# A change to a kernel

A Trainium2 kernel in raw Bass. Each change is traced through the code before it is run; then its result is given, and at the end why.

## The inputs

From the reference program:

~~~python
kernel_name = 'mk_seq_postln_d4_jaxref_r8_89b6f9'
~~~

The reference program's inputs, by name, type and shape:

~~~text
L0_attn_x: float32 [8, 512, 128]
L0_attn_W_disp: float32 [128, 256]
L0_attn_W_val: float32 [128, 128]
L0_attn_rel_pos_emb: float32 [64, 16]
L0_attn_W_strain: float32 [16, 16]
L0_attn_W_pos: float32 [16, 16]
L0_attn_W_bond: float32 [16, 1]
L0_attn_W_dmg: float32 [16, 16]
L0_attn_b_dmg: float32 [16]
L0_attn_W_dmg_out: float32 [16, 1]
L0_attn_b_dmg_out: float32 [1]
L0_attn_W_cproj: float32 [128, 128]
L0_ffn_Wr: float32 [128, 8]
L0_ffn_Wg: float32 [8, 128, 64]
L0_ffn_Wu: float32 [8, 128, 64]
L0_ffn_Wd: float32 [8, 64, 128]
L0_ffn_Sg: float32 [128, 128]
L0_ffn_Su: float32 [128, 128]
L0_ffn_Sd: float32 [128, 128]
L0_ffn_expert_bias: float32 [8]
L1_attn_w_qkv: float32 [128, 384]
L1_attn_w_out: float32 [128, 128]
L1_attn_b_out: float32 [128]
L1_ffn_gate_w: float32 [8, 128]
L1_ffn_experts_gate_up: float32 [8, 352, 128]
L1_ffn_experts_down: float32 [8, 128, 176]
L1_ffn_shared_gate_w: float32 [352, 128]
L1_ffn_shared_up_w: float32 [352, 128]
L1_ffn_shared_down_w: float32 [128, 352]
L1_ffn_shared_expert_gate_w: float32 [1, 128]
L2_attn_W_q: float32 [128, 128]
L2_attn_W_k: float32 [128, 128]
L2_attn_W_v: float32 [128, 128]
L2_ffn_gate_w: float32 [32, 128]
L2_ffn_w1: float32 [32, 128, 96]
L2_ffn_w3: float32 [32, 128, 96]
L2_ffn_w2: float32 [32, 96, 128]
L2_ffn_e_bias: float32 [32]
L3_attn_Wq: float32 [128, 128]
L3_attn_Wk: float32 [128, 128]
L3_attn_Wv: float32 [128, 128]
L3_attn_Wo: float32 [128, 128]
L3_attn_lambda_q1: float32 [4]
L3_attn_lambda_k1: float32 [4]
L3_attn_lambda_q2: float32 [4]
L3_attn_lambda_k2: float32 [4]
L3_attn_subln_g: float32 [8]
L3_ffn_wqkv: float32 [2, 128, 1536]
L3_ffn_q_scale: float32 [2, 64]
L3_ffn_k_scale: float32 [2, 64]
L3_ffn_wo: float32 [2, 512, 128]
L3_ffn_ln_g: float32 [2, 128]
L3_ffn_ln_b: float32 [2, 128]
L3_ffn_w1: float32 [2, 128, 682]
L3_ffn_b1: float32 [2, 682]
L3_ffn_w2: float32 [2, 341, 128]
L3_ffn_b2: float32 [2, 128]
~~~

## The kernel

This version passes the check below. Parts that the changes do not touch are left out, as marked.

~~~python
import math
from contextlib import ExitStack
import numpy as np
import concourse.bass as bass
from concourse import mybir
F32 = mybir.dt.float32
BF16 = mybir.dt.bfloat16
ALU = mybir.AluOpType
ACT = mybir.ActivationFunctionType
AX = mybir.AxisListType.X
P = 128
NB = 8
T = 512
TT = T // P
NTOK = NB * T // P
# ... lines 16 to 18 left out
class Signals:
    def __init__(self, sem, per, ahead=0):
        self.sem, self.per, self.ahead = sem, per, ahead
    def at(self, turn, n):
        if n < 0:
            turn, n = turn - 1, n + self.per
        return turn * self.per + n + self.ahead
class Stage:
# ... lines 27 to 31 left out
        for sem in Stage.CLEARED:
            self.nc.release_semaphore(sem)
        Stage.CLEARED = list(self.sems)
        for sem in self.sems:
            self.nc.gpsimd.sem_clear(sem)
    def sb(self, name, shape, dt=F32):
        return self.ctx.enter_context(self.nc.sbuf_tensor(name, shape, dt))
    def sem(self, name):
        self.sems.append(self.nc.alloc_semaphore(name))
        return self.sems[-1]
    def sig(self, name, per, ahead=0):
        return Signals(self.sem(name), per, ahead)
def layernorm(nc, tag, X, Y, PS, C, following):
    with ExitStack() as ctx:
# ... lines 46 to 56 left out
        spread = s.sem(f"{tag}_spread")
        block = ctx.enter_context(nc.Block())
        @block.sync
        def _(sp):
            if following:
                C["load"](sp, following)
        @block.tensor
        def _(pe):
            def mean(b):
                pe.matmul(PS[:, b, :], C["inv_d"], Y[:, b, :], start=True, stop=True).then_inc(mean_ready, 1)
            def variance(b):
                pe.wait_ge(squared, b + 1)
                for tt in range(TT):
                    n = b * TT + tt
                    mm = pe.matmul(PS[:, 0, n:n + 1], X[:, b, bass.ts(tt, P)], C["inv_d"][:, 0:1],
                                   start=True, stop=True)
                if b == NB - 1:
                    mm.then_inc(var_ready, 1)
            for b in range(LEAD):
                mean(b)
            for b in range(LEAD, NB):
                mean(b)
                variance(b - LEAD)
            for b in range(NB - LEAD, NB):
                variance(b)
            pe.wait_ge(rstd_ready, 1)
            for n in range(NTOK):
                mm = pe.matmul(PS[:, n // TT, bass.ts(n % TT, P)], rstd[:, n:n + 1].to_broadcast([P, P]),
                               C["ident"], start=True, stop=True)
                if n % TT == TT - 1:
                    mm.then_inc(spread, 1)
        @block.vector
        def _(dve):
            with dve.Fori(0, NB) as b:
                dve.wait_ge(mean_ready, b + 1)
                dve.tensor_tensor(Y[:, b, :], Y[:, b, :], PS[:, b, :], ALU.subtract).then_inc(centred, 1)
            dve.wait_ge(var_ready, 1)
            dve.tensor_scalar(std[:, :], PS[:, 0, 0:NTOK], 1e-5, None, ALU.add).then_inc(eps_added, 1)
            dve.wait_ge(std_ready, 1)
            dve.reciprocal(rstd[:, :], std[:, :]).then_inc(rstd_ready, 1)
            with dve.Fori(0, NB) as b:
                dve.wait_ge(spread, b + 1)
                dve.tensor_tensor(X[:, b, :], Y[:, b, :], PS[:, b, :], ALU.mult)
        @block.scalar
        def _(act):
            with act.Fori(0, NB) as b:
                act.wait_ge(centred, b + 1)
# ... lines 104 to 293 stand in the diff
    SW = 64 if causal else 32
    HG = P // SW
    NG = 8
    NO = NG * HG // 4
    MR = 6 * D
    NU = TT * HG
    NPR = HG // 2
    STEPS = NG * TT
    EARLY = 2
    STRIPS_AFTER = {0: (2,), 1: (3,), 2: (4,), 3: (5,), 4: (6,), 5: (7,)}
    FIRST_FILL = 2
    NP = 1 if causal else 2
    with ExitStack() as ctx:
# ... lines 307 to 333 left out
        parts_ready = s.sig(f"{tag}_parts_ready", 1)
        spread = s.sig(f"{tag}_spread", 2 * NG)
# ... lines 336 to 356 left out
        block = ctx.enter_context(nc.Block())
# ... lines 358 to 377 left out
        def _(pool):
            pool.memset(neg_max[:, :, :, :], 0.0).then_inc(set_up, 1)
            pool.memset(v_aug[:, :, :, :], 0.0).then_inc(set_up, 1)
            pool.wait_ge(set_up, 2)
            pool.memset(v_aug[:, :, :, 8:9], 1.0).then_inc(set_up, 1)
        @block.tensor
        def _(pe):
# ... lines 385 to 433 left out
            def fill_strips(b, g):
                bank = 0 if g < EARLY else 6
                pe.wait_ge(parts_ready.sem, parts_ready.at(b, 1))
# ... lines 437 to 444 left out
                for n in range(2):
# ... lines 446 to 449 left out
                    mm.then_inc(spread.sem, 1)
# ... lines 451 to 461 left out
            def body(b, before, after):
# ... lines 463 to 486 left out
                for g in range(NG):
                    for st in range(TT):
                        ahead = g + 2 < NG
# ... lines 490 to 528 left out
        def _(act):
            C["weights"](act, tag)
            if not causal:
                act.wait_ge(lam_in, 1)
                act.activation(lam[:, 2:4], lam[:, 0:2], ACT.Exp).then_inc(lam_exp, 1)
            def copy_x(b):
                act.activation(xs[:, :], X[:, b, :], ACT.Copy).then_inc(xs_ready.sem, 1)
            def keep_strips(b, g):
                bank = 0 if g < EARLY else 6
                if g >= EARLY:
                    act.wait_ge(spread.sem, spread.at(b, 2 * g + 1))
                    act.activation(q_str[:, g, :], PS[:, bank, :], ACT.Copy).then_inc(q_kept.sem, 1)
                act.wait_ge(spread.sem, spread.at(b, 2 * g + 2))
# ... lines 542 to 550 left out
            def body(b, before, after):
# ... lines 552 to 555 left out
                for g in range(NG):
                    for st in range(TT):
                        n = T - first_query(st)
                        step = g * TT + st
                        if step >= 3:
                            act.wait_ge(pv_done.sem, pv_done.at(b, step - 2))
                        for pr in range(NPR):
# ... lines 563 to 565 left out
                            act.activation(probs[:, step % 3, 2 * pr:2 * pr + 2, 0:n], PS[:, bank:bank + 2, 0:n],
                                           ACT.Exp).then_inc(exped.sem, 1)
# ... lines 568 to 583 left out
        def _(dve):
            dve.sem_inc(done.sem, 1)
            C["weights"](dve, tag)
            if not causal:
                for n in range(2):
                    dve.tensor_tensor(sq[:, 4 * n:4 * n + 4], W["lam_q"][:, 4 * n:4 * n + 4],
                                      W["lam_k"][:, 4 * n:4 * n + 4], ALU.mult).then_inc(lam_step, 1)
# ... lines 591 to 594 left out
                dve.tensor_tensor(lam[:, 4:5], lam[:, 3:4], lam[:, 2:3], ALU.subtract).then_inc(lam_step, 1)
# ... lines 596 to 609 left out
            def negate(b, g, before=None):
                rows = neg_max[:, g % 2, :, :].rearrange("p t (j w) -> p t j w", w=SW)
# ... lines 612 to 617 left out
                dve.tensor_scalar(rows[:, :, :, MR], m, -1.0, None, ALU.mult).then_inc(max_step.sem, 1)
# ... lines 619 to 626 left out
                dve.tensor_copy(rows[:, :, :, MR + 1], mx_rest[:, :, :]).then_inc(max_step.sem, 1)
# ... lines 628 to 635 left out
            def make_qk(b, n, before):
                dve.wait_ge(qk_ready.sem, qk_ready.at(b, n + 1))
                if n == 0 and before is not None:
                    dve.wait_ge(parts_ready.sem, parts_ready.at(before, 1))
# ... lines 640 to 649 left out
            def split(b, before):
# ... lines 651 to 656 left out
                if before is not None:
                    dve.wait_ge(spread.sem, spread.at(before, 2 * NG))
# ... lines 659 to 665 left out
                dve.tensor_tensor(qk_parts[:, 2, :, :], qk[:, :, :], qk_parts[:, 1, :, :], ALU.subtract)\
                   .then_inc(parts_ready.sem, 1)
# ... lines 668 to 694 left out
            def add_x(b):
                dve.wait_ge(projected.sem, projected.at(b, 1))
                if causal:
                    y = dve.scalar_tensor_tensor(Y[:, b, :], PS[:, 3, :], W["b_out"], X[:, b, :], ALU.add, ALU.add)
                else:
                    y = dve.tensor_tensor(Y[:, b, :], PS[:, 3, :], X[:, b, :], ALU.add)
                y.then_inc(done.sem, 1)
# ... lines 702 to 751 left out
def attn3(nc, tag, X, Y, PS, C, W, scratch):
    NG, HG, MR = 8, 4, 24
    PAIRS, UNITS, STEPS = 64, 128, 32
    RING = 4
    with ExitStack() as ctx:
# ... lines 757 to 760 left out
        parts = s.sb(f"{tag}_parts", [P, 2, 3, T], BF16)
# ... lines 762 to 787 left out
        parts_ready = s.sig(f"{tag}_parts_ready", 1)
        parts_out = s.sig(f"{tag}_parts_out", 16)
        loaded = [s.sig(f"{tag}_loaded{half}", 48 * 16) for half in range(2)]
# ... lines 791 to 815 left out
        block = ctx.enter_context(nc.Block())
# ... lines 817 to 832 left out
        def bank_of(what, after, in_tail=False):
            units = []
# ... lines 835 to 847 left out
        def _(sp):
            sp.wait_ge(strips_set, 5)
            for b in range(NB):
                sp.wait_ge(v_ready.sem, v_ready.at(b, 0))
                sp.dma_start(xs[:, :], X[:, b, :]).then_inc(xs_ready.sem, 16)
                sp.wait_ge(parts_ready.sem, parts_ready.at(b, 1))
                for half in range(2):
                    sp.wait_ge(loaded[half].sem, loaded[half].at(b, 0))
                sp.dma_start(scratch.rearrange("(p c) -> p c", p=P), parts[:, :, :, :].rearrange("p n i t -> p (n i t)"))                  .then_inc(parts_out.sem, 16)
                sp.wait_ge(parts_out.sem, parts_out.at(b, 16))
                for half in range(2):
                    if b > 1:
                        sp.wait_ge(shifted.sem, shifted.at(b - 2, UNITS))
                    for n, tile in enumerate((q_str, k_str)):
                        for term, part in enumerate(TERMS):
                            for j in range(HG):
                                first = 32 * j + 4 * term
                                at = ((32 * j + 4 * half) * 2 + n) * 3 + part[n]
                                src = bass.AP(tensor=scratch.tensor, offset=scratch.offset + at * T,
                                              ap=[[8 * 6 * T, 4], [6 * T, 4], [1, T]])
                                sp.dma_start(tile[first:first + 4, b % 2, 4 * half:4 * half + 4, :], src)                                  .then_inc(loaded[half].sem, 16)
        @block.gpsimd
        def _(pool):
# ... lines 871 to 890 left out
            def split_max(b, g):
                rows = neg_max[:, g % 2, :, :].rearrange("p t (j w) -> p t j w", w=32)
# ... lines 893 to 905 left out
            def body(b, before, after, turn):
                for g in range(NG):
                    if g == 1 and after is not None:
                        split(after)
                    at, ahead = later(b, after, g)
# ... lines 911 to 918 left out
        def _(pe):
# ... lines 920 to 950 left out
            def pv(b, g, st):
                step = 4 * g + st
# ... lines 953 to 961 left out
            def turn_max(b, g):
                pe.wait_ge(neg_ready.sem, neg_ready.at(b, g + 1))
                bank = pair(q_max_ready, b, g + 1)
                turned = PS[:, bank, 0:T // 2].bitcast(BF16)
# ... lines 966 to 985 left out
            def sums(b):
# ... lines 987 to 998 left out
            def body(b, before, after, turn):
# ... lines 1000 to 1002 left out
                for g in range(NG):
                    at, ahead = later(b, after, g)
# ... lines 1005 to 1059 left out
        def _(act):
# ... lines 1061 to 1087 left out
            def body(b, before, after, turn):
                for g in range(NG):
                    for st in range(TT):
                        step = 4 * g + st
# ... lines 1092 to 1117 left out
        def _(dve):
# ... lines 1119 to 1164 left out
            def add_x(b, bank):
                dve.wait_ge(projected.sem, projected.at(b, 1))
                dve.tensor_tensor(Y[:, b, :], PS[:, bank, :], X[:, b, :], ALU.add).then_inc(done.sem, 1)
            units = [0]
# ... lines 1169 to 1171 left out
            def body(b, before, after, turn):
                if before is not None:
                    units[0] = 0
                for g in range(NG):
                    at, ahead = later(b, after, g)
# ... lines 1177 to 1223 left out
def attn0(nc, tag, X, Y, PS, C, W, scratch):
# ... lines 1225 to 1231 left out
    with ExitStack() as ctx:
# ... lines 1233 to 1246 left out
        tot = s.sb(f"{tag}_tot", [P, TT, 16])
        rtot = s.sb(f"{tag}_rtot", [P, TT, 16])
# ... lines 1249 to 1273 left out
        turned = s.sig(f"{tag}_turned", 2 * TT)
# ... lines 1275 to 1290 left out
        block = ctx.enter_context(nc.Block())
# ... lines 1292 to 1353 left out
        def _(pool):
# ... lines 1355 to 1361 left out
            def damage(n):
# ... lines 1363 to 1365 left out
                part = [row.ap[0][0], row.ap[0][1]]
# ... lines 1367 to 1378 left out
        def _(pe):
# ... lines 1380 to 1433 left out
            def products(b, i):
# ... lines 1435 to 1438 left out
                for hh in range(4):
                    h = 4 * quad + hh
                    for half in range(2):
                        rows = slice(64 * half, 64 * half + 64)
# ... lines 1443 to 1512 left out
        def _(act):
# ... lines 1514 to 1546 left out
        def _(dve):
# ... lines 1548 to 1591 left out
            def sums(b, tt):
# ... lines 1593 to 1690 left out
def attn2(nc, tag, X, Y, PS, C, W):
    with ExitStack() as ctx:
# ... lines 1693 to 1708 left out
        spread = s.sig(f"{tag}_spread", 1)
# ... lines 1710 to 1713 left out
        block = ctx.enter_context(nc.Block())
        @block.tensor
        def _(pe):
            C["weights"](pe, tag)
            with pe.Fori(0, NB) as b:
                pe.wait_ge(done.sem, done.at(b, 0))
                for n, name in enumerate(("q", "k", "v")):
                    mm = pe.matmul(PS[:, n, :], W[name], X[:, b, :], start=True, stop=True)
                mm.then_inc(projected.sem, 1)
                for n in range(2):
                    pe.wait_ge(squared.sem, squared.at(b, n + 1))
                    for t in range(TT):
                        mm = pe.matmul(PS[:, 3, 4 * n + t:4 * n + t + 1], sq[:, n, bass.ts(t, P)],
                                       W["ones"][:, 0:1], start=True, stop=True)
                mm.then_inc(summed.sem, 1)
                pe.wait_ge(rnorm_ready.sem, rnorm_ready.at(b, 1))
                for n in range(2):
                    for t in range(TT):
                        col = 4 * n + t
                        mm = pe.matmul(PS[:, 4 + n, bass.ts(t, P)], rnorm[:, col:col + 1].to_broadcast([P, P]),
                                       C["ident"], start=True, stop=True)
                mm.then_inc(spread.sem, 1)
        @block.scalar
        def _(act):
            with act.Fori(0, NB) as b:
                act.wait_ge(done.sem, done.at(b, 0))
                act.wait_ge(projected.sem, projected.at(b, 1))
                for n in range(2):
                    act.activation(sq[:, n, :], PS[:, n, :], ACT.Square).then_inc(squared.sem, 1)
                act.activation(v_sb[:, :], PS[:, 2, :], ACT.Copy).then_inc(copied.sem, 1)
                act.activation(q_sb[:, :], PS[:, 0, :], ACT.Copy).then_inc(copied.sem, 1)
                act.wait_ge(summed.sem, summed.at(b, 1))
                act.activation(norm[:, :], PS[:, 3, 0:8], ACT.Sqrt).then_inc(norm_ready.sem, 1)
        @block.vector
        def _(dve):
# ... lines 1749 to 1771 left out
def local_ffn(nc, tag, X, Y, PS, C, W):
    HID_T = 3
    LAYERS, HALVES, TILES = 2, 2 * TT, 8
# ... lines 1775 to 1778 left out
    with ExitStack() as ctx:
# ... lines 1780 to 1791 left out
        tot = s.sb(f"{tag}_tot", [P, 2, 4])
# ... lines 1793 to 1825 left out
        turned = s.sig(f"{tag}_turned", HALVES)
        turned_kept = s.sig(f"{tag}_turned_kept", HALVES)
# ... lines 1828 to 1846 left out
        block = ctx.enter_context(nc.Block())
# ... lines 1848 to 1884 left out
        def _(sp):
# ... lines 1886 to 1931 left out
        def _(pool):
# ... lines 1933 to 1939 left out
            def normalise(u, n):
                g = u * HALVES + n
                pool.wait_ge(inverted.sem, inverted.at(u, n + 1))
                pool.tensor_tensor(probs[:, g % 2, :, :], probs[:, g % 2, :, :],
                                   inv_tot[:, g % 2, :].rearrange("p (h o) -> p h o", o=1).to_broadcast([P, 4, P]),
                                   ALU.mult).then_inc(normed.sem, 1)
# ... lines 1946 to 1958 left out
        def _(pe):
# ... lines 1960 to 1979 left out
            def scores(u, n):
# ... lines 1981 to 1986 left out
                for odd in range(2):
                    for blk in range(2):
                        rows = slice(64 * blk, 64 * blk + 64)
                        pe.matmul(PS[rows, odd, 256 * side:256 * side + 256], C["ident_bf"][:, rows],
                                  W["mask_first" if tt == 0 else "mask"], start=True, stop=False)
                for i in range(2):
                    pair = 2 * side + i
                    for blk in range(2):
                        for odd in range(2):
                            rows = slice(64 * odd, 64 * odd + 64)
                            first = tt * P + 64 * blk
# ... lines 1998 to 2001 left out
            def turn(u, n):
                g = u * HALVES + n
                pe.wait_ge(normed.sem, normed.at(u, n + 1))
                before = half_before(u, n, 1)
                if before:
                    pe.wait_ge(turned_kept.sem, turned_kept.at(before[0], before[1] + 1))
                for i in range(4):
                    mm = pe.transpose(PS[:, 2, bass.ts(i, P)], probs[:, g % 2, i, :], C["ident"])
                mm.then_inc(turned.sem, 1)
            def products(u, n):
                tt, side = n // 2, n % 2
                g, gv = u * HALVES + n, u * TT + tt
                pe.wait_ge(turned_kept.sem, turned_kept.at(u, n + 1))
# ... lines 2015 to 2020 left out
                for i in range(2):
                    for blk in range(2):
                        for odd in range(2):
                            hd = 2 * (2 * side + i) + odd
                            at = v_even[:, gv % 2, bass.ts(hd, 64)] if blk == 0 else v[:, gv % 3, bass.ts(hd, 64)]
                            first = 256 * side + P * i + 64 * blk
# ... lines 2027 to 2030 left out
            def make_v(u, tt):
# ... lines 2032 to 2034 left out
                pe.matmul(bank, h[:, u % 3, bass.ts(tt, P)], w(u, "v"), start=True, stop=True).then_inc(v_made.sem, 1)
# ... lines 2036 to 2049 left out
            def gate(u, i):
# ... lines 2051 to 2095 left out
        def _(act):
            act.preload_act_table_set("natural_log_exp_and_others")
            C["weights"](act, tag)
            def invert_norm(u, m):
# ... lines 2100 to 2103 left out
                act.activation(bank, bank, ACT.Exp, scale=-0.5).then_inc(rnorm_ready.sem, 1)
# ... lines 2105 to 2111 left out
            def exps(u, n):
# ... lines 2113 to 2115 left out
                if before:
                    act.wait_ge(turned.sem, turned.at(before[0], before[1] + 1))
                    act.wait_ge(inverted.sem, inverted.at(before[0], before[1] + 1))
                for i in range(4):
                    first = 256 * side + P * (i % 2)
# ... lines 2121 to 2136 left out
            def invert_std(u):
# ... lines 2138 to 2141 left out
                act.activation(bank, bank, ACT.Exp, scale=-0.5).then_inc(rstd_ready.sem, 1)
# ... lines 2143 to 2169 left out
        def _(dve):
# ... lines 2171 to 2181 left out
            def cross(u, m):
# ... lines 2183 to 2187 left out
                dve.scalar_tensor_tensor(crossed[:, g % 2, :], PS[:, 4 + m % 2, :], factor(u, m), tab,
                                         ALU.mult, ALU.mult).then_inc(crossed_ready.sem, 1)
            def keep_straight(u, m):
# ... lines 2191 to 2195 left out
                dve.scalar_tensor_tensor(straight[:, g % 3, :], PS[:, 4 + m % 2, :], factor(u, m), tab,
                                         ALU.mult, ALU.mult).then_inc(straight_ready.sem, 1)
# ... lines 2198 to 2215 left out
            def invert(u, n):
# ... lines 2217 to 2221 left out
                dve.reciprocal(inv_tot[:, g % 2, :], tot[:, g % 2, :]).then_inc(inverted.sem, 1)
            def keep_turned(u, n):
                g = u * HALVES + n
                dve.wait_ge(turned.sem, turned.at(u, n + 1))
# ... lines 2226 to 2228 left out
                dve.tensor_copy(probs_t[:, g % 2, :, :].rearrange("p h i -> p (h i)"), PS[:, 2, :])\
                   .then_inc(turned_kept.sem, 1)
# ... lines 2231 to 2250 left out
            def normalise_mid(u):
# ... lines 2252 to 2255 left out
                dve.scalar_tensor_tensor(hn[:, :], centre[:, :], w(u, "ln_g"), PS[:, bank_of[u, "var"], :],
                                         ALU.mult, ALU.mult).then_inc(hn_ready.sem, 1)
# ... lines 2258 to 2265 left out
            def add_ffn(u):
# ... lines 2267 to 2275 left out
                else:
                    dve.sem_inc(done.sem, 1)
# ... lines 2278 to 2301 left out
                    if half_at(period, n, -2):
                        keep_o(*half_at(period, n, -2))
                    if due(period, n, 6) is not None:
                        normalise_mid(due(period, n, 6))
class Pack:
    def __init__(self):
        self.items, self.cols = [], 0
    def add(self, name, array):
        self.items.append((name, array, self.cols))
        self.cols += array.shape[1]
    def data(self, dtype):
        out = np.zeros((P, self.cols), dtype)
# ... lines 2314 to 2326 stand in the diff
    return out.reshape(nt, P, w.shape[1]).transpose(1, 0, 2).reshape(P, -1)
def padded(w, cols):
    out = np.zeros((w.shape[0], cols), w.dtype)
    out[:, :w.shape[1]] = w
    return out
def lay_out(a, bf):
    fs, bs = {}, {}
    def stage(name):
        fs[name], bs[name] = Pack(), Pack()
        return fs[name], bs[name]
    f, h = stage("const")
    f.add("inv_d", np.full((P, P), 1.0 / P, np.float32))
    f.add("ident", np.eye(P, dtype=np.float32))
    f.add("eps", np.full((P, 1), 1e-5, np.float32))
    h.add("ident_bf", np.eye(P).astype(bf))
    f, h = stage("m0")
    E, D, F = a["L0_ffn_Wg"].shape
    nt = (E * F + 128) // P
    f.add("router", a["L0_ffn_Wr"])
    f.add("bias", np.tile(a["L0_ffn_expert_bias"], (P, 1)))
# ... lines 2347 to 2353 stand in the diff
    SI = a["L1_ffn_shared_gate_w"].shape[0]
    nt = -(-(E * I + SI) // P)
    f.add("router", np.concatenate([a["L1_ffn_gate_w"], a["L1_ffn_shared_expert_gate_w"]], 0).T)
    f.add("gate", padded(np.concatenate([gu[:, :I].reshape(-1, P), a["L1_ffn_shared_gate_w"]], 0).T, nt * P))
# ... lines 2358 to 2364 stand in the diff
    f.add("router", a["L2_ffn_gate_w"].T)
    f.add("bias", np.tile(a["L2_ffn_e_bias"], (P, 1)))
# ... lines 2367 to 2373 stand in the diff
    out = np.zeros((P, 2, 3, len(heads), P), bf)
    for g, hs in enumerate(heads):
        for j, h in enumerate(hs):
            for term, parts in enumerate(TERMS):
                for e in range(D):
                    for n in range(2):
                        out[h * D + e, n, parts[n], g, j * SW + term * D + e] = 1
    return out.reshape(P, -1)
def attn_common(f, h, D, SW, heads, bf):
    ones, strip = np.zeros((2, P, P // SW), np.float32)
    for j in range(P // SW):
        ones[j * SW + 6 * D:j * SW + 6 * D + 3, j] = 1
# ... lines 2386 to 2388 left out
    h.add("strips", strips(heads, D, SW, bf))
    picks(f)
def picks(f):
    pick_o, pick_sum = np.zeros((P, 32), np.float32), np.zeros((P, 32), np.float32)
# ... lines 2393 to 2398 left out
def more_layout(a, bf, stage):
# ... lines 2400 to 2406 left out
    attn_common(f, h, 8, 64, [[2 * g, 2 * g + 1] for g in range(8)], bf)
    mask = np.where(np.arange(P)[None, :] > np.arange(P)[:, None], -1e10, 0.0)
# ... lines 2409 to 2417 left out
    rows = np.arange(P).reshape(4, 4, 8).transpose(1, 0, 2).reshape(P)
# ... lines 2419 to 2436 left out
def rest_layout(a, bf, stage):
# ... lines 2438 to 2443 left out
    for l in range(2):
# ... lines 2445 to 2452 left out
        hid = a["L3_ffn_w2"].shape[1]
# ... lines 2454 to 2504 left out
def build(nc, x_d, out_d, f_d, b_d, fs, bs, stages):
    Stage.CLEARED = []
    with ExitStack() as top:
        X = top.enter_context(nc.sbuf_tensor("X", [P, NB, T], F32))
        Y = top.enter_context(nc.sbuf_tensor("Y", [P, NB, T], F32))
        PS = top.enter_context(nc.psum_tensor("PS", [P, NB, T], F32))
        x_loaded = top.enter_context(nc.semaphore("x_loaded"))
        stored = top.enter_context(nc.semaphore("stored"))
        def load(eng, name):
            wf, wb, sem, _ = bufs[name]
# ... lines 2515 to 2519 left out
        def hold(ctx, name):
            wf = ctx.enter_context(nc.sbuf_tensor(f"w_{name}", [P, fs[name].cols], F32))
            wb = ctx.enter_context(nc.sbuf_tensor(f"wb_{name}", [P, max(bs[name].cols, 1)], BF16))
            sem = top.enter_context(nc.semaphore(f"{name}_weights"))
# ... lines 2524 to 2527 left out
        scratch = nc.dram_tensor("scratch", (TT * 16 * 2 * 64 * P,), F32, kind="Internal").ap()
        strip_scratch = nc.dram_tensor("strip_scratch", (P * 6 * T,), BF16, kind="Internal").ap()
        first, last = stages
        bufs = {}
        C = dict(hold(top, "const"), weights=weights, load=load)
        names = ("a0", "m0", "a1", "m1", "a2", "m2", "a3", "f3")
        held = ExitStack()
        views = hold(held, names[first])
        with ExitStack() as ctx:
            block = ctx.enter_context(nc.Block())
            @block.sync
            def _(sp):
                sp.dma_start(X[:, :, :], x_d.rearrange("p (b t) -> p b t", b=NB)).then_inc(x_loaded, 16)
                load(sp, "const")
                load(sp, names[first])
                sp.wait_ge(x_loaded, 16)
# ... lines 2544 to 2554 stand in the diff
        for n in range(first, last + 1):
            stage_of[names[n]](views)
            held.close()
            following = names[n + 1] if n < last else None
            if following:
                views = hold(held, following)
            layernorm(nc, f"ln{n}", X, Y, PS, C, following)
        with ExitStack() as ctx:
            block = ctx.enter_context(nc.Block())
            @block.sync
            def _(sp):
                sp.dma_start(out_d.rearrange("p (b t) -> p b t", b=NB), X[:, :, :]).then_inc(stored, 16)
                sp.wait_ge(stored, 16)
def kernel(**inputs):
# ... lines 2569 to 2571 left out
    bf = ml_dtypes.bfloat16
    a = {k: np.asarray(v) for k, v in inputs.items()}
    x = np.ascontiguousarray(a["L0_attn_x"].reshape(NB * T, P).T)
    fs, bs = lay_out(a, bf)
# ... lines 2576 to 2578 left out
    x_d = nc.dram_tensor("x_dram", x.shape, F32, kind="ExternalInput").ap()
    for name in fs:
        arrays[f"{name}_f_dram"] = fs[name].data(np.float32)
        f_d[name] = nc.dram_tensor(f"{name}_f_dram", (P, fs[name].cols), F32, kind="ExternalInput").ap()
        if bs[name].cols:
            arrays[f"{name}_b_dram"] = bs[name].data(bf)
            b_d[name] = nc.dram_tensor(f"{name}_b_dram", (P, bs[name].cols), BF16, kind="ExternalInput").ap()
    out_d = nc.dram_tensor("out_dram", (P, NB * T), F32, kind="ExternalOutput").ap()
# ... lines 2587 to 2589 left out
~~~

## The check

Each version is built for the chip and then run in the instruction-level simulator with its race detector on. The run must end, and the outputs must be finite and agree with the reference within bounds. A version can fail by a data race, a semaphore race, a deadlock, NaN or inf, wrong values, a read of memory that it has not written, or a refusal by the build. The simulator fills memory that was never written with NaN and refuses most reads of bytes that still belong to an earlier tile.

## Change 1, to the kernel above

~~~diff
--- before.py
+++ after.py
@@ -104,190 +104,241 @@
                 act.activation(X[:, b, :], Y[:, b, :], ACT.Square).then_inc(squared, 1)
             act.wait_ge(eps_added, 1)
             act.activation(std[:, :], std[:, :], ACT.Sqrt).then_inc(std_ready, 1)
-def moe(nc, tag, X, Y, PS, C, W, kind, E, K, NT):
-    EW = E + (1 if kind in ("top_softmax", "softmax_top") else 0)
+def moe(nc, tag, X, Y, PS, C, W, kind, E, K, sizes, chunks, ring, lead, scratch):
+    units = [e for e, n in enumerate(sizes) for _ in range(n)]
+    NT = -(-len(units) // P)
+    EW = len(sizes) if kind != "top_softmax" else E
     NV = E + 8 - K
     NR = W["router"].shape[1]
     SENT, PICKED = -3e38, 3e38
+    LAG, KEEP = 2, 2
+    TURN = 4 if NT == 5 else 5
+    chunk_of = [c for c, n in enumerate(chunks) for _ in range(n)]
+    NC = len(chunks)
+    def pieces(f):
+        rows = units[f * P:(f + 1) * P]
+        cuts = [0] + [i for i in range(1, len(rows)) if rows[i] != rows[i - 1]] + [len(rows)]
+        return [(a, z, rows[a]) for a, z in zip(cuts, cuts[1:]) if rows[a] < EW]
+    in_chunk = [sum(len(pieces(f)) for f in range(len(chunk_of)) if chunk_of[f] == c) for c in range(NC)]
+    last_of = [sum(chunks[:c + 1]) - 1 for c in range(NC)]
+    by_batch = scratch[0:NB * EW * T].rearrange("(b e t) -> b e t", e=EW, t=T)
     with ExitStack() as ctx:
         s = Stage(nc, ctx)
         vals = s.sb(f"{tag}_vals", [P, NTOK, NV])
-        top = s.sb(f"{tag}_top", [P, NTOK, 8])
-        marked = s.sb(f"{tag}_marked", [P, NTOK, NV])
         score = s.sb(f"{tag}_score", [P, NTOK, NR])
-        wt = s.sb(f"{tag}_wt", [P, NTOK, EW])
         tot = s.sb(f"{tag}_tot", [P, NTOK])
         rtot = s.sb(f"{tag}_rtot", [P, NTOK])
-        parts = s.sb(f"{tag}_parts", [P, NTOK, 96], BF16)
-        partsT = s.sb(f"{tag}_partsT", [96, NB, T], BF16)
+        top = s.sb(f"{tag}_top", [P, TT, 8])
+        marked = s.sb(f"{tag}_marked", [P, TT, NV])
+        wt = s.sb(f"{tag}_wt", [P, 2, TT, EW])
+        sums = s.sb(f"{tag}_sums", [P, 2, TT])
+        rows = s.sb(f"{tag}_rows", [EW, 2, T])
+        spread = s.sb(f"{tag}_spread", [P, ring, NT, T])
         silu = s.sb(f"{tag}_silu", [P, 3, T])
-        prod = s.sb(f"{tag}_prod", [P, T])
+        prod = s.sb(f"{tag}_prod", [P, 2, T])
         hid = s.sb(f"{tag}_hid", [P, 3, T])
+        cleared = s.sem(f"{tag}_cleared")
         logits_ready = s.sem(f"{tag}_logits_ready")
-        step = s.sem(f"{tag}_router_step")
+        step = s.sem(f"{tag}_step")
         exp_in = s.sem(f"{tag}_exp_in")
         exp_out = s.sem(f"{tag}_exp_out")
-        cleared = s.sem(f"{tag}_cleared")
-        parts_ready = s.sem(f"{tag}_parts_ready")
-        turned = s.sem(f"{tag}_turned")
-        turned_kept = s.sem(f"{tag}_turned_kept")
+        wt_ready = s.sig(f"{tag}_wt_ready", 1)
+        turned = s.sig(f"{tag}_turned", 1)
+        rows_kept = s.sig(f"{tag}_rows_kept", 1)
+        written = [s.sig(f"{tag}_written{i}", 16) for i in range(2)]
+        loaded = [[s.sig(f"{tag}_loaded{i}_{c}", in_chunk[c] * 16) for c in range(NC)] for i in range(ring)]
         gate_ready = s.sig(f"{tag}_gate_ready", NT)
         up_ready = s.sig(f"{tag}_up_ready", NT)
         silu_ready = s.sig(f"{tag}_silu_ready", NT)
-        prod_ready = s.sig(f"{tag}_prod_ready", NT, ahead=1)
-        hid_ready = s.sig(f"{tag}_hid_ready", NT, ahead=1)
-        hid_used = s.sig(f"{tag}_hid_used", NT, ahead=1)
-        out_kept = s.sig(f"{tag}_out_kept", 1, ahead=1)
+        prod_ready = s.sig(f"{tag}_prod_ready", NT)
+        hid_ready = s.sig(f"{tag}_hid_ready", NT)
+        hid_used = s.sig(f"{tag}_hid_used", NT)
+        out_kept = s.sig(f"{tag}_out_kept", 1)
         block = ctx.enter_context(nc.Block())
-        LOG = PS[:, 0:2, :].rearrange("p a b -> p (a b)")[:, 0:NTOK * 32].rearrange("p (n e) -> p n e", e=32)
+        LOG = PS[:, 4:6, :].rearrange("p a b -> p (a b)")[:, 0:NTOK * 32].rearrange("p (n e) -> p n e", e=32)
+        TILES = NB * NT
+        @block.sync
+        def _(sp):
+            for b in range(NB):
+                sp.wait_ge(rows_kept.sem, rows_kept.at(b, 1))
+                sp.dma_start(by_batch[b], rows[:, b % 2, :]).then_inc(written[b % 2].sem, 16)
+                sp.wait_ge(written[b % 2].sem, written[b % 2].at(b // 2, 16))
+                for f in range(len(chunk_of)):
+                    c = chunk_of[f]
+                    if b >= ring and (f == 0 or chunk_of[f - 1] != c):
+                        sp.wait_ge(hid_ready.sem, hid_ready.at(b - ring, last_of[c] + 1))
+                    for first, end, e in pieces(f):
+                        sp.dma_start(spread[first:end, b % ring, f, :],
+                                     by_batch[b, e:e + 1, :].to_broadcast([end - first, T]))\
+                          .then_inc(loaded[b % ring][c].sem, 16)
         @block.gpsimd
         def _(pool):
-            pool.memset(parts[:, :, :], 0.0).then_inc(cleared, 1)
             pool.memset(vals[:, :, E:NV], SENT).then_inc(cleared, 1)
+            pool.wait_ge(cleared, 1)
+            if kind == "top_softmax":
+                pool.memset(spread[:, :, NT - 1, :], 1.0).then_inc(cleared, 1)
+            elif len(units) % P:
+                pool.memset(spread[len(units) % P:P, :, NT - 1, :], 0.0).then_inc(cleared, 1)
+            else:
+                pool.sem_inc(cleared, 1)
         @block.tensor
         def _(pe):
-            pe.sem_inc(hid_used.sem, 1)
+            def turn(b):
+                pe.wait_ge(wt_ready.sem, wt_ready.at(b, 1))
+                if b >= 2:
+                    pe.wait_ge(rows_kept.sem, rows_kept.at(b - 2, 1))
+                for t in range(TT):
+                    mm = pe.transpose(PS[0:EW, 4 + b % 2, bass.ts(t, P)], wt[:, b % 2, t, :], C["ident"])
+                mm.then_inc(turned.sem, 1)
+            def enter(b, f):
+                if b * NT + f >= 2:
+                    pe.wait_ge(silu_ready.sem, silu_ready.at(b, f - 1))
+                pe.matmul(PS[:, (b * NT + f) % 2, :], W["gate"][:, bass.ts(f, P)], X[:, b, :],
+                          start=True, stop=True).then_inc(gate_ready.sem, 1)
+                if b * NT + f >= 2:
+                    pe.wait_ge(prod_ready.sem, prod_ready.at(b, f - 1))
+                pe.matmul(PS[:, 2 + (b * NT + f) % 2, :], W["up"][:, bass.ts(f, P)], X[:, b, :],
+                          start=True, stop=True).then_inc(up_ready.sem, 1)
+            def down(g):
+                b, f = divmod(g, NT)
+                pe.wait_ge(hid_ready.sem, hid_ready.at(b, f + 1))
+                if f == 0 and b >= 2:
+                    pe.wait_ge(out_kept.sem, out_kept.at(b - 2, 1))
+                pe.matmul(PS[:, 6 + b % 2, :], W["down"][:, bass.ts(f, P)], hid[:, g % 3, :],
+                          start=(f == 0), stop=(f == NT - 1)).then_inc(hid_used.sem, 1)
             C["weights"](pe, tag)
             for n in range(NTOK):
                 mm = pe.matmul(LOG[:, n, 0:NR], X[:, n // TT, bass.ts(n % TT, P)], W["router"],
                                start=True, stop=True)
             mm.then_inc(logits_ready, 1)
-            pe.wait_ge(parts_ready, 1)
             for b in range(NB):
-                TP = PS[:, b, 0:T // 2].bitcast(BF16)
-                for t in range(TT):
-                    mm = pe.transpose(TP[0:96, bass.ts(t, P)], parts[:, b * TT + t, :], C["ident_bf"])
-                mm.then_inc(turned, 1)
-            pe.wait_ge(turned_kept, NB)
-            def down(b, f):
-                pe.wait_ge(hid_ready.sem, hid_ready.at(b, f + 1))
-                if f == 0:
-                    pe.wait_ge(out_kept.sem, out_kept.at(b, 0))
-                pe.matmul(PS[:, 6, :], W["down"][:, bass.ts(f, P)], hid[:, f % 3, :],
-                          start=(f == 0), stop=(f == NT - 1)).then_inc(hid_used.sem, 1)
-            with pe.Fori(0, NB) as b:
                 for f in range(NT):
-                    if f >= 2:
-                        pe.wait_ge(silu_ready.sem, silu_ready.at(b, f - 1))
-                        pe.wait_ge(hid_ready.sem, hid_ready.at(b, f - 1))
-                    else:
-                        pe.wait_ge(hid_ready.sem, hid_ready.at(b, 0))
-                    pe.matmul(PS[:, f % 2, :], W["gate"][:, bass.ts(f, P)], X[:, b, :],
-                              start=True, stop=True).then_inc(gate_ready.sem, 1)
-                    pe.matmul(PS[:, 2 + f % 2, :], W["up"][:, bass.ts(f, P)], X[:, b, :], start=True, stop=True)
-                    pe.matmul(PS[:, 4 + f % 2, :], W["sel"][:, bass.ts(f, P)], partsT[:, b, :],
-                              start=True, stop=True).then_inc(up_ready.sem, 1)
-                    if f >= 2:
-                        down(b, f - 2)
-                down(b, NT - 2)
-                down(b, NT - 1)
+                    enter(b, f)
+                    if b == 0 and f == 1:
+                        for ahead in range(lead):
+                            turn(ahead)
+                    if b * NT + f >= LAG:
+                        down(b * NT + f - LAG)
+                    if f == TURN and b + lead < NB:
+                        turn(b + lead)
+            for g in range(TILES - LAG, TILES):
+                down(g)
         @block.scalar
         def _(act):
-            if kind == "top_softmax":
-                act.wait_ge(exp_in, 1)
-                act.activation(score[:, :, :], score[:, :, :], ACT.Exp).then_inc(exp_out, 1)
-            elif kind == "softmax_top":
-                act.wait_ge(exp_in, 1)
-                act.activation(score[:, :, :], score[:, :, :], ACT.Exp).then_inc(exp_out, 1)
-            else:
+            def keep_rows(b):
+                act.wait_ge(turned.sem, turned.at(b, 1))
+                if b >= 2:
+                    act.wait_ge(written[b % 2].sem, written[b % 2].at(b // 2 - 1, 16))
+                act.copy(rows[:, b % 2, :], PS[0:EW, 4 + b % 2, :]).then_inc(rows_kept.sem, 1)
+            if kind == "sigmoid_top":
                 act.wait_ge(logits_ready, 1)
                 act.activation(score[:, 0:NTOK // 2, :], LOG[:, 0:NTOK // 2, 0:NR], ACT.Sigmoid)
                 act.activation(score[:, NTOK // 2:, :], LOG[:, NTOK // 2:, 0:NR], ACT.Sigmoid).then_inc(exp_out, 1)
-            with act.Fori(0, NB) as b:
+            else:
+                act.wait_ge(exp_in, 1)
+                act.activation(score[:, :, :], score[:, :, :], ACT.Exp).then_inc(exp_out, 1)
+            for b in range(NB):
                 for f in range(NT):
+                    g = b * NT + f
                     act.wait_ge(gate_ready.sem, gate_ready.at(b, f + 1))
-                    if f >= 3:
+                    if g >= 3:
                         act.wait_ge(prod_ready.sem, prod_ready.at(b, f - 2))
-                    else:
-                        act.wait_ge(prod_ready.sem, prod_ready.at(b, 0))
-                    act.activation(silu[:, f % 3, :], PS[:, f % 2, :], ACT.Silu).then_inc(silu_ready.sem, 1)
+                    act.activation(silu[:, g % 3, :], PS[:, (b * NT + f) % 2, :], ACT.Silu).then_inc(silu_ready.sem, 1)
+                    if b == 0 and f == 1:
+                        for ahead in range(lead):
+                            keep_rows(ahead)
+                    if f == TURN and b + lead < NB:
+                        keep_rows(b + lead)
         @block.vector
         def _(dve):
-            dve.sem_inc(prod_ready.sem, 1)
-            dve.sem_inc(hid_ready.sem, 1)
-            dve.sem_inc(out_kept.sem, 1)
             chain = [0]
             def then(ins):
                 chain[0] += 1
                 ins.then_inc(step, 1)
                 dve.wait_ge(step, chain[0])
-            def over(a, n):
-                return a.rearrange("p (n o) -> p n o", o=1).to_broadcast([P, NTOK, n])
+            def over(a, n, count):
+                return a.rearrange("p (n o) -> p n o", o=1).to_broadcast([P, count, n])
+            def pick(b):
+                for t in range(TT):
+                    m = dve.max(top[:, t, :], vals[:, b * TT + t, 0:E])
+                then(m)
+                then(dve.memset(top[:, :, K:8], SENT))
+            def mark(b):
+                for t in range(TT):
+                    m = dve.match_replace(marked[:, t, :], top[:, t, :], vals[:, b * TT + t, :], PICKED)
+                then(m)
+                then(dve.tensor_scalar(marked[:, :, 0:E], marked[:, :, 0:E], 1e38, None, ALU.is_ge))
+            def weigh(b):
+                mine = bass.ts(b, TT)
+                if b >= 2:
+                    dve.wait_ge(turned.sem, turned.at(b - 2, 1))
+                if kind == "softmax_top":
+                    dve.tensor_tensor(wt[:, b % 2, :, 0:E], vals[:, mine, 0:E], marked[:, :, 0:E], ALU.mult)
+                    dve.tensor_copy(wt[:, b % 2, :, E:EW], score[:, mine, E:EW]).then_inc(wt_ready.sem, 1)
+                else:
+                    then(dve.tensor_tensor(wt[:, b % 2, :, :], score[:, mine, :], marked[:, :, 0:E], ALU.mult))
+                    then(dve.tensor_reduce(sums[:, 0, :], wt[:, b % 2, :, :], AX, ALU.add))
+                    then(dve.reciprocal(sums[:, 1, :], sums[:, 0, :]))
+                    dve.tensor_tensor(wt[:, b % 2, :, :], wt[:, b % 2, :, :], over(sums[:, 1, :], E, TT), ALU.mult)\
+                       .then_inc(wt_ready.sem, 1)
+            def add_x(b):
+                dve.wait_ge(hid_used.sem, hid_used.at(b, NT))
+                dve.tensor_tensor(Y[:, b, :], X[:, b, :], PS[:, 6 + b % 2, :], ALU.add).then_inc(out_kept.sem, 1)
             C["weights"](dve, tag)
-            dve.wait_ge(logits_ready, 1)
+            dve.wait_ge(cleared, 2)
             if kind == "top_softmax":
                 bias = W["bias"].rearrange("p (o e) -> p o e", o=1).to_broadcast([P, NTOK, E])
-                dve.wait_ge(cleared, 2)
+                dve.wait_ge(logits_ready, 1)
                 then(dve.tensor_tensor(vals[:, :, 0:E], LOG[:, :, 0:E], bias, ALU.add))
-                pick_from = vals
+                then(dve.tensor_reduce(tot[:, :], vals[:, :, 0:E], AX, ALU.max))
+                dve.tensor_tensor(score[:, :, :], vals[:, :, 0:E], over(tot[:, :], E, NTOK), ALU.subtract)\
+                   .then_inc(exp_in, 1)
             elif kind == "softmax_top":
+                dve.wait_ge(logits_ready, 1)
                 then(dve.tensor_reduce(tot[:, :], LOG[:, :, 0:E], AX, ALU.max))
-                then(dve.tensor_tensor(score[:, :, 0:E], LOG[:, :, 0:E], over(tot[:, :], E), ALU.subtract))
+                then(dve.tensor_tensor(score[:, :, 0:E], LOG[:, :, 0:E], over(tot[:, :], E, NTOK), ALU.subtract))
                 dve.tensor_scalar(score[:, :, E:E + 1], LOG[:, :, E:E + 1], -1.0, None, ALU.mult).then_inc(exp_in, 1)
                 dve.wait_ge(exp_out, 1)
                 then(dve.tensor_reduce(tot[:, :], score[:, :, 0:E], AX, ALU.add))
                 then(dve.reciprocal(rtot[:, :], tot[:, :]))
-                dve.wait_ge(cleared, 2)
-                then(dve.tensor_tensor(vals[:, :, 0:E], score[:, :, 0:E], over(rtot[:, :], E), ALU.mult))
+                then(dve.tensor_tensor(vals[:, :, 0:E], score[:, :, 0:E], over(rtot[:, :], E, NTOK), ALU.mult))
+                then(dve.tensor_scalar(score[:, :, E:EW], score[:, :, E:EW], 1.0, None, ALU.add))
+                then(dve.reciprocal(score[:, :, E:EW], score[:, :, E:EW]))
             else:
                 bias = W["bias"].rearrange("p (o e) -> p o e", o=1).to_broadcast([P, NTOK, E])
                 dve.wait_ge(exp_out, 1)
-                dve.wait_ge(cleared, 2)
                 then(dve.tensor_tensor(vals[:, :, 0:E], score[:, :, 0:E], bias, ALU.add))
-            for n in range(NTOK):
-                m = dve.max(top[:, n, :], vals[:, n, 0:E])
-            then(m)
-            then(dve.memset(top[:, :, K:8], SENT))
-            for n in range(NTOK):
-                m = dve.match_replace(marked[:, n, :], top[:, n, :], vals[:, n, :], PICKED)
-            then(m)
-            then(dve.tensor_scalar(marked[:, :, 0:E], marked[:, :, 0:E], 1e38, None, ALU.is_ge))
-            if kind == "top_softmax":
-                best = top[:, :, 0:1].to_broadcast([P, NTOK, E])
-                dve.tensor_tensor(score[:, :, :], vals[:, :, 0:E], best, ALU.subtract).then_inc(exp_in, 1)
-                dve.wait_ge(exp_out, 1)
-                source = score
-            elif kind == "softmax_top":
-                source = vals
-            else:
-                source = score
-            then(dve.tensor_tensor(wt[:, :, 0:E], source[:, :, 0:E], marked[:, :, 0:E], ALU.mult))
-            if kind != "softmax_top":
-                then(dve.tensor_reduce(tot[:, :], wt[:, :, 0:E], AX, ALU.add))
-                then(dve.reciprocal(rtot[:, :], tot[:, :]))
-                then(dve.tensor_tensor(wt[:, :, 0:E], wt[:, :, 0:E], over(rtot[:, :], E), ALU.mult))
-            if kind == "top_softmax":
-                then(dve.memset(wt[:, :, E:EW], 1.0))
-            elif kind == "softmax_top":
-                then(dve.tensor_scalar(score[:, :, E:EW], score[:, :, E:EW], 1.0, None, ALU.add))
-                then(dve.reciprocal(wt[:, :, E:EW], score[:, :, E:EW]))
-            then(dve.tensor_copy(parts[:, :, 0:EW], wt[:, :, :]))
-            then(dve.tensor_tensor(wt[:, :, :], wt[:, :, :], parts[:, :, 0:EW], ALU.subtract))
-            then(dve.tensor_copy(parts[:, :, 32:32 + EW], wt[:, :, :]))
-            then(dve.tensor_tensor(wt[:, :, :], wt[:, :, :], parts[:, :, 32:32 + EW], ALU.subtract))
-            dve.tensor_copy(parts[:, :, 64:64 + EW], wt[:, :, :]).then_inc(parts_ready, 1)
+            for b in range(lead):
+                pick(b)
+                mark(b)
+                if kind == "top_softmax" and b == 0:
+                    dve.wait_ge(exp_out, 1)
+                weigh(b)
             for b in range(NB):
-                dve.wait_ge(turned, b + 1)
-                dve.tensor_copy(partsT[:, b, :], PS[:, b, 0:T // 2].bitcast(BF16)[0:96, :]).then_inc(turned_kept, 1)
-            with dve.Fori(0, NB) as b:
                 for f in range(NT):
+                    g = b * NT + f
                     dve.wait_ge(silu_ready.sem, silu_ready.at(b, f + 1))
                     dve.wait_ge(up_ready.sem, up_ready.at(b, f + 1))
-                    if f >= 1:
-                        dve.wait_ge(hid_ready.sem, hid_ready.at(b, f))
-                    else:
-                        dve.wait_ge(hid_ready.sem, hid_ready.at(b, 0))
-                    dve.tensor_tensor(prod[:, :], silu[:, f % 3, :], PS[:, 2 + f % 2, :], ALU.mult)\
+                    dve.tensor_tensor(prod[:, g % 2, :], silu[:, g % 3, :], PS[:, 2 + (b * NT + f) % 2, :], ALU.mult)\
                        .then_inc(prod_ready.sem, 1)
+                    if f < len(chunk_of) and (f == 0 or chunk_of[f - 1] != chunk_of[f]):
+                        dve.wait_ge(loaded[b % ring][chunk_of[f]].sem,
+                                    loaded[b % ring][chunk_of[f]].at(b // ring, 16 * in_chunk[chunk_of[f]]))
+                    if g >= 3:
+                        dve.wait_ge(hid_used.sem, hid_used.at(b, f - 2))
                     dve.wait_ge(prod_ready.sem, prod_ready.at(b, f + 1))
-                    if f >= 3:
-                        dve.wait_ge(hid_used.sem, hid_used.at(b, f - 2))
-                    else:
-                        dve.wait_ge(hid_used.sem, hid_used.at(b, 0))
-                    dve.tensor_tensor(hid[:, f % 3, :], prod[:, :], PS[:, 4 + f % 2, :], ALU.mult)\
+                    dve.tensor_tensor(hid[:, g % 3, :], prod[:, g % 2, :], spread[:, b % ring, f, :], ALU.mult)\
                        .then_inc(hid_ready.sem, 1)
-                dve.wait_ge(hid_used.sem, hid_used.at(b, NT))
-                dve.tensor_tensor(Y[:, b, :], X[:, b, :], PS[:, 6, :], ALU.add).then_inc(out_kept.sem, 1)
+                    if f == KEEP and b >= 1:
+                        add_x(b - 1)
+                    if b + lead < NB:
+                        if f == 0:
+                            pick(b + lead)
+                        if f == 1:
+                            mark(b + lead)
+                        if f == 2:
+                            weigh(b + lead)
+            add_x(NB - 1)
 TERMS = [(0, 0), (0, 1), (1, 0), (0, 2), (2, 0), (1, 1)]
 def attn(nc, tag, X, Y, PS, C, W, causal):
     D = 8 if causal else 4
@@ -2314,13 +2365,6 @@
         for _, a, at in self.items:
             out[:a.shape[0], at:at + a.shape[1]] = a
         return out
-def moe_sel(sizes, dtype):
-    units = np.concatenate([np.full(n, e) for e, n in enumerate(sizes)])
-    nt = -(-len(units) // P)
-    sel = np.zeros((96, nt * P), dtype)
-    for part in range(3):
-        sel[32 * part + units, np.arange(len(units))] = 1
-    return sel
 def tiles_of(w, nt):
     out = np.zeros((nt * P, w.shape[1]), w.dtype)
     out[:w.shape[0]] = w
@@ -2347,7 +2391,6 @@
     f.add("gate", np.concatenate([a["L0_ffn_Wg"].transpose(1, 0, 2).reshape(D, -1), a["L0_ffn_Sg"]], 1))
     f.add("up", np.concatenate([a["L0_ffn_Wu"].transpose(1, 0, 2).reshape(D, -1), a["L0_ffn_Su"]], 1))
     f.add("down", tiles_of(np.concatenate([a["L0_ffn_Wd"].reshape(-1, D), a["L0_ffn_Sd"]], 0), nt))
-    h.add("sel", moe_sel([F] * E + [128], bf))
     f, h = stage("m1")
     gu = a["L1_ffn_experts_gate_up"]
     E, I = gu.shape[0], gu.shape[1] // 2
@@ -2358,7 +2401,6 @@
     f.add("up", padded(np.concatenate([gu[:, I:].reshape(-1, P), a["L1_ffn_shared_up_w"]], 0).T, nt * P))
     f.add("down", tiles_of(np.concatenate([a["L1_ffn_experts_down"].transpose(0, 2, 1).reshape(-1, P),
                                            a["L1_ffn_shared_down_w"].T], 0), nt))
-    h.add("sel", moe_sel([I] * E + [SI], bf))
     f, h = stage("m2")
     E, D, I = a["L2_ffn_w1"].shape
     nt = E * I // P
@@ -2367,7 +2409,6 @@
     f.add("gate", a["L2_ffn_w1"].transpose(1, 0, 2).reshape(D, -1))
     f.add("up", a["L2_ffn_w3"].transpose(1, 0, 2).reshape(D, -1))
     f.add("down", tiles_of(a["L2_ffn_w2"].reshape(-1, D), nt))
-    h.add("sel", moe_sel([I] * E, bf))
     more_layout(a, bf, stage)
     return fs, bs
 def strips(heads, D, SW, bf):
@@ -2544,11 +2585,11 @@
                 weights(sp, "const")
         stage_of = {
             "a0": lambda w: attn0(nc, "a0", X, Y, PS, C, w, scratch),
-            "m0": lambda w: moe(nc, "m0", X, Y, PS, C, w, "top_softmax", 8, 2, 5),
+            "m0": lambda w: moe(nc, "m0", X, Y, PS, C, w, "top_softmax", 8, 2, [64] * 8 + [P], [1, 3], 2, 2, scratch),
             "a1": lambda w: attn(nc, "a1", X, Y, PS, C, w, True),
-            "m1": lambda w: moe(nc, "m1", X, Y, PS, C, w, "softmax_top", 8, 2, 14),
+            "m1": lambda w: moe(nc, "m1", X, Y, PS, C, w, "softmax_top", 8, 2, [176] * 8 + [352], [1, 3, 5, 5], 2, 1, scratch),
             "a2": lambda w: attn2(nc, "a2", X, Y, PS, C, w),
-            "m2": lambda w: moe(nc, "m2", X, Y, PS, C, w, "sigmoid_top", 32, 4, 24),
+            "m2": lambda w: moe(nc, "m2", X, Y, PS, C, w, "sigmoid_top", 32, 4, [96] * 32, [1, 2, 4, 5, 6, 6], 1, 1, scratch),
             "a3": lambda w: attn3(nc, "a3", X, Y, PS, C, w, strip_scratch),
             "f3": lambda w: local_ffn(nc, "f3", X, Y, PS, C, w),
         }
~~~

### Trace

1. Hunks in order.
 - `moe` signature and buffers: `sel`, `parts`, `partsT` go; `rows` [EW,2,T], `spread` [P,ring,NT,T], `sums`, two-slot `wt` and `prod` come; `top` and `marked` shrink to one batch.
 - Semaphores: `written`, `loaded`, `rows_kept`, `wt_ready` are new; the `ahead=1` offsets go.
 - LOG moves to banks 4,5; a sync queue sends weights through DRAM `scratch`; PE, Act and DVE loops are unrolled; out accumulates in banks 6,7.
 - `moe_sel` and the three `h.add("sel", ...)` go.
 - Three calls gain sizes, chunks, ring, lead, scratch.

2. Shapes. m0: 8*64+128=640 units, NT=5, EW=8, `chunk_of` covers f=0..3, and each of these has two pieces, so `in_chunk`=[2,6]. Tile 4 has only e=8, and `chunk_of` does not reach it. Scratch has 4*16*2*64*128=1048576 floats; the most used is 8*32*512=131072. In bounds.

3. Is every byte of `spread` written before use? m0 tile 4: pool memset 1.0. m1 tile 13 partitions 96..127: `len(units) % P` is 96, memset 0.0 from partition 96. m2: remainder 0, so `sem_inc`. DVE executes `wait_ge(cleared, 2)` first. The memsets and the DMA pieces touch disjoint partitions or tiles. The m1 pad rows multiply zero-padded gate and up columns by 0. Written everywhere.

4. Router values. m0 subtracts the row maximum of `vals`, the same number as the former `top[:, :, 0:1]`; Exp, mask and renormalise follow, so the result is unchanged. m1: `vals` normalised, times mask; column 8 becomes 1/(1+exp(-x)). m2: sigmoid score times mask over sum. m0's shared expert gets 1.0 from `spread`. NV=E+8-K leaves sentinels for the SENT entries of `top`: 14 columns and 36 columns, memset by pool and covered by `cleared`. Exact fp32 weights replace the three bf16 parts. No value is lost.

5. LOG against the transposes: turn(0) writes `PS[0:EW, 4, ...]`. Can a LOG read be outstanding? PE waits `wt_ready` 1. In m0 `vals` is formed for all 32 token groups under `then`; in m1 the last LOG read carries `exp_in`, and DVE passes `exp_out` before weigh(0); in m2 Act reads both halves of LOG and the second increments `exp_out`. All reads precede `wt_ready`. Later, turn(2) waits `rows_kept.at(0, 1)`=1, so Act has left bank 4.

6. Transpose operands: in [128,EW] fp32, identity [128,128] fp32, out [EW,128] fp32 in PSUM. The Trainium skill's TensorE page gives the form in.T @ identity, and four outputs fill 512 columns of one bank. `act.copy` reads PSUM and writes SBUF with shapes [EW,512] both. Legal.

7. `wt` slots: weigh(b) for b>=2 waits `turned.at(b - 2, 1)`. m1's first multiply carries no increment, but the `tensor_copy` behind it on the same queue does; the VectorE queue is strict FIFO, and the unchanged layout of several instructions with an increment on the last is used for `max` too. Could the first still be incomplete when PE reads? The VectorE queue is strict FIFO, so the copy's completion follows the multiply's.

8. `rows` and DRAM. keep_rows(2) waits `written[0].at(0, 16)`=16, which the batch-0 store gives; the batch-2 store needs rows_kept 3, after this wait, so no foreign increment can meet it. SP waits the store's full 16 before reading the same DRAM bytes, which is what the Trainium skill's DMA page asks of dependent DMAs. Each batch has its own DRAM region. Every load is later waited by DVE, so none survives the block.

9. `loaded`. m0 b=0: chunk 0 waits 32, chunk 1 waits 96. b=2 reuses slot 0: SP first waits `hid_ready.at(0, 1)`=1 for chunk 0 and `hid_ready.at(0, 4)`=4 for chunk 1. hid(0,0) comes after DVE's wait for the earlier load, so increments of turn 1 cannot fill turn 0's count. m2, ring 1: b=1 chunk 5 waits hid_ready 24, last reader of tile 23. Last: b=7 waits 8*192=1536 on chunk 5. Each wait names a full total.

10. Main rings with g=b*NT+f. m0 g=0: enter, silu, prod slot 0, hid slot 0. g=5 (b=1,f=0): gate waits `silu_ready.at(1, -1)`=4, thus silu(3) has freed bank 1; up waits prod_ready 4, prod(3) freed bank 3. Act waits `prod_ready.at(1, -2)`=3, so prod(2) freed silu slot 2. hid waits hid_used 3, so down(2) freed slot 2. g=39: gate waits 38, hid waits 37. Consistent.

11. `prod` lost its `hid_ready` wait. Is slot g%2 safe? Its last reader is hid(g-2). Before writing prod(g), DVE has passed prod_ready g for hid(g-1), whose producer prod(g-1) was issued after hid(g-2). On the strictly ordered DVE the older read has ended. The RAW is covered by `prod_ready.at(b, f + 1)`.

12. Same-engine statistics: `top`, `marked`, the sums and the reciprocal each pass `then` before their reader. Rewriting `marked` for b+1 follows pick(b+1), which has two `then` waits after weigh(b). `over(..., TT)` gives [P,4,E]. No stale operand.

13. Out banks. down(b,0) for b=2 waits out_kept 1, which add_x(0) gives at DVE (1,2). add_x(0) waits hid_used NT; PE issues down(NT-1) after enter(1,1), before anything requiring DVE (1,2) output. Banks alternate 6,7, so reading bank 6 meets writes only in 7.

14. Cycles. m0: PE turn(0), turn(1) after enter(0,1) need only DVE's lead section. turn(2) at (0,4) needs weigh(2) at DVE (0,2), which needs turned 1 and hid(0,2), which needs loads after rows_kept 1. Act does keep_rows(0), keep_rows(1) after silu(0,1), already enabled. m2: turn(1) at (0,5) follows down(3), needing hid(0,3) and chunk 2 of batch 0, which SP issued without further waits. SP at b=1 waits rows_kept 2, given at Act (0,5); DVE (1,0) is later. m0's last turn is turn(7) at b=5. No cycle.

15. Space: m2 has X,Y 32 KiB, weights 36 and a little, `spread` 48, other tiles about 30; m1 is similar with `spread` 56 and weights 21. Far below 208 KiB. Semaphores are about 25 a stage.

16. Removing `sel` leaves the bf16 packs of m0..m2 without columns. `if bs[name].cols` skips the DRAM tensor and `max(bs[name].cols, 1)` keeps a buffer. The bodies of `load` and `weights` are left out; whether they skip the bf16 load is not visible, though the two printed guards point to it. Other users of `sel` are not printed.

17. Weighing: no fault follows from the printed lines. The riskiest new access is DVE's read of `spread` filled through DRAM and reused by ring; the full-count `loaded` wait and SP's `hid_ready.at(b - ring, last_of[c] + 1)` close it. The remaining doubt is the unseen zero-column loading and details of the broadcast access pattern. The forecast is a pass.

Verdict before the run: it passes the check (chance of passing: 85 in 100).

### Result

The version passed the check.

## Why change 1 passed

A near version failed with a data race:

~~~text
RaceCondition: Serialization hazard (Pool instruction with Q7 core 6 writing SBUF partitions 96-111 then Pool instruction with Q7 core 0 writing SBUF partitions 96-111): the earlier instruction is Pool instruction #273 and engine Pool is only synchronized with Pool instructions through #272 when the current instruction issues; two Q7 cores both reading, or both writing, the same 16 SBUF partitions at the same time can corrupt data and hang the Pool engine (seen on trn2 hardware). Make the Pool engine wait for the earlier instruction's completion before it issues the current one.
Earlier instruction:
[cut]
~~~

From that version to this one:

~~~diff
--- before.py
+++ after.py
@@ -175,4 +175,5 @@
         def _(pool):
             pool.memset(vals[:, :, E:NV], SENT).then_inc(cleared, 1)
+            pool.wait_ge(cleared, 1)
             if kind == "top_softmax":
                 pool.memset(spread[:, :, NT - 1, :], 1.0).then_inc(cleared, 1)
~~~

The weak place is the pair of Pool memsets in m1. `pool.memset(vals[:, :, E:NV], SENT)` starts at partition 0, so Q7 core 6 writes partitions 96-111. m1 has 8*176+352 = 1760 units and 1760 % 128 = 96, so the next memset, `spread[len(units) % P:P, :, NT - 1, :]`, starts at partition 96, where Q7 core 0 writes 96-111.

The bytes differ, but two cores write the same 16 partitions. The message states the rule: the Pool engine must wait for the earlier instruction's completion before it issues such a second one. `pool.wait_ge(cleared, 1)` does this, and only the first memset's increment can meet it. Without that line the near version failed with exactly this pair, core 6 then core 0 on 96-111. The message does not name the stage, but of the three moe calls only m1 gives this pair: m0's second memset starts at partition 0, and m2 has a remainder of 0 and only increments. The removed `parts` memset also began at partition 0, so the old pair kept each core on its own partitions.

The other new orders hold too: full `loaded` totals before DVE reads `spread`, and `hid_ready.at(b - ring, last_of[c] + 1)` before SP overwrites it.

On a chip. No chip run of this version is shown, and a pass in the simulator leaves that open.

The trace in hindsight. No step examined the Pool pair. Step 3 had its facts, "memset 0.0 from partition 96", but asked only whether the bytes were written; step 1 omits the new wait, and step 17 ranks `spread` through DRAM as riskiest.

Step 4 is false: "14 columns and 36 columns, memset by pool". Those are NV; `vals[:, :, E:NV]` is 6 columns in m1 and 4 in m2.

Step 7 leans on the strict FIFO queue and on the use for `max`; the pipe emptying, the Trainium skill's VectorE page says, is no data-visibility fence.

Step 9's totals recount correctly and carry the pass on the loads. Step 16 rested on the left-out bodies of `load` and `weights`; the pass settles that doubt and the broadcast pattern for the build and simulator.

